# Attention stage of the feed-forward block: the probability-times-value accumulation split into two key halves over four PSUM quadrants, drained per head pair and summed by a fold matmul

A Trainium2 kernel in raw Bass, reviewed for correctness before it was run.

## The reference

~~~python
import numpy as np
import jax
import jax.numpy as jnp
def _softmax(x, axis=-1):
    return jax.nn.softmax(x, axis=axis)
def _gelu(x):
    return jax.nn.gelu(x, approximate=True)
def _silu(x):
    return jax.nn.silu(x)
def _sigmoid(x):
    return jax.nn.sigmoid(x)
def _layernorm(x, axis=-1, eps=1e-05):
    m = jnp.mean(x, axis=axis, keepdims=True)
    v = jnp.var(x, axis=axis, keepdims=True)
    return (x - m) / jnp.sqrt(v + eps)
def _scatter_add(tgt, idx, src, axis=0):
    return tgt.at[idx].add(src)
def _segment_sum(src, seg, n):
    return jax.ops.segment_sum(src, seg, n)
kernel_name = 'mk_prb_d1_jaxref_r2_1eebad'
def setup_inputs(seed: int=0):
    np.random.seed(seed)
    _w = jnp.asarray
    def _L0_attn_setup():
        import jax, jax.numpy as jnp
        import numpy as np
        N_HEADS = 16
        SEG = 64
        EPS = 1e-06
        def _sigma(x):
            return jax.nn.elu(x) + 1.0
        def _infini_attention(x, W_q, W_k, W_v, W_o, beta_param):
            B, T, D = x.shape
            H = N_HEADS
            dk = D // H
            assert T % SEG == 0
            S = T // SEG
            def proj(W):
                y = (x @ W.T).reshape(B, T, H, dk).transpose(0, 2, 1, 3)
                return y.reshape(B, H, S, SEG, dk).transpose(2, 0, 1, 3, 4)
            Qs, Ks, Vs = (proj(W_q), proj(W_k), proj(W_v))
            beta = jax.nn.sigmoid(beta_param).reshape(1, H, 1, 1)
            causal = jnp.triu(jnp.ones((SEG, SEG), dtype=bool), k=1)
            inv_sqrt_dk = 1.0 / jnp.sqrt(jnp.asarray(dk, x.dtype))
            M0 = jnp.zeros((B, H, dk, dk), dtype=x.dtype)
            z0 = jnp.zeros((B, H, dk), dtype=x.dtype)
            def step(carry, qkv):
                M, z = carry
                q, k, v = qkv
                sq = _sigma(q)
                denom_q = jnp.sum(sq * z[:, :, None, :], axis=-1, keepdims=True) + EPS
                A_mem = jnp.matmul(sq, M) / denom_q
                scores = jnp.matmul(q, jnp.swapaxes(k, -2, -1)) * inv_sqrt_dk
                scores = jnp.where(causal, -jnp.inf, scores)
                A_dot = jnp.matmul(jax.nn.softmax(scores, axis=-1), v)
                A_s = beta * A_mem + (1.0 - beta) * A_dot
                sk = _sigma(k)
                denom_k = jnp.sum(sk * z[:, :, None, :], axis=-1, keepdims=True) + EPS
                V_prev = jnp.matmul(sk, M) / denom_k
                M_new = M + jnp.einsum('bhtk,bhtv->bhkv', sk, v - V_prev)
                z_new = z + jnp.sum(sk, axis=-2)
                return ((M_new, z_new), A_s)
            (M, z), outs = jax.lax.scan(step, (M0, z0), (Qs, Ks, Vs))
            out = outs.transpose(1, 3, 0, 2, 4).reshape(B, S * SEG, H, dk)
            out = outs.transpose(1, 2, 0, 3, 4).reshape(B, H, T, dk)
            out = out.transpose(0, 2, 1, 3).reshape(B, T, D)
            out = out @ W_o.T
            return (out, M.mean(0), z.mean(0))
        def _reference_tuple_inner(x, W_q, W_k, W_v, W_o, beta_param):
            return _infini_attention(x, W_q, W_k, W_v, W_o, beta_param)
        key = jax.random.key(seed)
        kx, kq, kk, kv, ko = jax.random.split(key, 5)
        B, T, D = (4, 2048, 512)
        scale = D ** (-0.5)
        return {'x': jax.random.normal(kx, (B, T, D), dtype=jnp.float32), 'W_q': jax.random.normal(kq, (D, D), dtype=jnp.float32) * scale, 'W_k': jax.random.normal(kk, (D, D), dtype=jnp.float32) * scale, 'W_v': jax.random.normal(kv, (D, D), dtype=jnp.float32) * scale, 'W_o': jax.random.normal(ko, (D, D), dtype=jnp.float32) * scale, 'beta_param': jnp.zeros((N_HEADS,), dtype=jnp.float32)}
    _L0_attn_in = _L0_attn_setup()
    def _L0_ffn_setup():
        import jax, jax.numpy as jnp
        import numpy as np
        B, S, D, H, F = (4, 2048, 512, 16, 2048)
        CAP = 0.125
        ROPE_BASE = 10000.0
        def rmsnorm(x, g):
            return x * jax.lax.rsqrt(jnp.mean(x * x, -1, keepdims=True) + 1e-06) * g
        def rope(t, pos):
            hd = t.shape[-1]
            inv = 1.0 / ROPE_BASE ** (jnp.arange(0, hd, 2, dtype=jnp.float32) / hd)
            f = pos[:, None, :, None].astype(jnp.float32) * inv
            emb = jnp.concatenate([f, f], axis=-1)
            cos, sin = (jnp.cos(emb), jnp.sin(emb))
            rot = jnp.concatenate([-t[..., hd // 2:], t[..., :hd // 2]], axis=-1)
            return t * cos + rot * sin
        key = jax.random.key(seed)
        ks = jax.random.split(key, 9)
        scale = 0.02
        x = jax.random.normal(ks[0], (B, S, D), jnp.float32)
        causal = jnp.where(jnp.tril(jnp.ones((S, S), bool)), 0.0, -1000000000.0).astype(jnp.float32)
        attention_mask = jnp.broadcast_to(causal[None, None], (B, 1, S, S))
        position_ids = jnp.broadcast_to(jnp.arange(S, dtype=jnp.int32), (B, S))
        return {'x': x, 'attention_mask': attention_mask, 'position_ids': position_ids, 'router_w': jax.random.normal(ks[1], (D, 1), jnp.float32) * scale, 'router_b': jnp.zeros((1,), jnp.float32), 'wq': jax.random.normal(ks[2], (D, D), jnp.float32) * scale, 'wk': jax.random.normal(ks[3], (D, D), jnp.float32) * scale, 'wv': jax.random.normal(ks[4], (D, D), jnp.float32) * scale, 'wo': jax.random.normal(ks[5], (D, D), jnp.float32) * scale, 'w1': jax.random.normal(ks[6], (D, F), jnp.float32) * scale, 'w2': jax.random.normal(ks[7], (F, D), jnp.float32) * scale, 'ln1': jnp.ones((D,), jnp.float32), 'ln2': jnp.ones((D,), jnp.float32)}
    _L0_ffn_in = _L0_ffn_setup()
    _d = {'L0_attn_x': _L0_attn_in['x'], 'L0_attn_W_q': _L0_attn_in['W_q'], 'L0_attn_W_k': _L0_attn_in['W_k'], 'L0_attn_W_v': _L0_attn_in['W_v'], 'L0_attn_W_o': _L0_attn_in['W_o'], 'L0_attn_beta_param': _L0_attn_in['beta_param'], 'L0_ffn_attention_mask': _L0_ffn_in['attention_mask'], 'L0_ffn_position_ids': _L0_ffn_in['position_ids'], 'L0_ffn_router_w': _L0_ffn_in['router_w'], 'L0_ffn_router_b': _L0_ffn_in['router_b'], 'L0_ffn_wq': _L0_ffn_in['wq'], 'L0_ffn_wk': _L0_ffn_in['wk'], 'L0_ffn_wv': _L0_ffn_in['wv'], 'L0_ffn_wo': _L0_ffn_in['wo'], 'L0_ffn_w1': _L0_ffn_in['w1'], 'L0_ffn_w2': _L0_ffn_in['w2'], 'L0_ffn_ln1': _L0_ffn_in['ln1'], 'L0_ffn_ln2': _L0_ffn_in['ln2']}
    _x0 = _d['L0_attn_x']
    _d['L0_attn_x'] = jax.random.normal(jax.random.fold_in(jax.random.key(seed), 1), (1, 8192, 512), dtype=_x0.dtype)
    del _x0
    return _d
def reference(L0_attn_x, L0_attn_W_q, L0_attn_W_k, L0_attn_W_v, L0_attn_W_o, L0_attn_beta_param, L0_ffn_attention_mask, L0_ffn_position_ids, L0_ffn_router_w, L0_ffn_router_b, L0_ffn_wq, L0_ffn_wk, L0_ffn_wv, L0_ffn_wo, L0_ffn_w1, L0_ffn_w2, L0_ffn_ln1, L0_ffn_ln2):
    def _L0_attn_ref(x, W_q, W_k, W_v, W_o, beta_param):
        import jax, jax.numpy as jnp
        import numpy as np
        N_HEADS = 16
        SEG = 64
        EPS = 1e-06
        def _sigma(x):
            return jax.nn.elu(x) + 1.0
        def _infini_attention(x, W_q, W_k, W_v, W_o, beta_param):
            B, T, D = x.shape
            H = N_HEADS
            dk = D // H
            assert T % SEG == 0
            S = T // SEG
            def proj(W):
                y = (x @ W.T).reshape(B, T, H, dk).transpose(0, 2, 1, 3)
                return y.reshape(B, H, S, SEG, dk).transpose(2, 0, 1, 3, 4)
            Qs, Ks, Vs = (proj(W_q), proj(W_k), proj(W_v))
            beta = jax.nn.sigmoid(beta_param).reshape(1, H, 1, 1)
            causal = jnp.triu(jnp.ones((SEG, SEG), dtype=bool), k=1)
            inv_sqrt_dk = 1.0 / jnp.sqrt(jnp.asarray(dk, x.dtype))
            M0 = jnp.zeros((B, H, dk, dk), dtype=x.dtype)
            z0 = jnp.zeros((B, H, dk), dtype=x.dtype)
            def step(carry, qkv):
                M, z = carry
                q, k, v = qkv
                sq = _sigma(q)
                denom_q = jnp.sum(sq * z[:, :, None, :], axis=-1, keepdims=True) + EPS
                A_mem = jnp.matmul(sq, M) / denom_q
                scores = jnp.matmul(q, jnp.swapaxes(k, -2, -1)) * inv_sqrt_dk
                scores = jnp.where(causal, -jnp.inf, scores)
                A_dot = jnp.matmul(jax.nn.softmax(scores, axis=-1), v)
                A_s = beta * A_mem + (1.0 - beta) * A_dot
                sk = _sigma(k)
                denom_k = jnp.sum(sk * z[:, :, None, :], axis=-1, keepdims=True) + EPS
                V_prev = jnp.matmul(sk, M) / denom_k
                M_new = M + jnp.einsum('bhtk,bhtv->bhkv', sk, v - V_prev)
                z_new = z + jnp.sum(sk, axis=-2)
                return ((M_new, z_new), A_s)
            (M, z), outs = jax.lax.scan(step, (M0, z0), (Qs, Ks, Vs))
            out = outs.transpose(1, 3, 0, 2, 4).reshape(B, S * SEG, H, dk)
            out = outs.transpose(1, 2, 0, 3, 4).reshape(B, H, T, dk)
            out = out.transpose(0, 2, 1, 3).reshape(B, T, D)
            out = out @ W_o.T
            return (out, M.mean(0), z.mean(0))
        def _reference_tuple_inner(x, W_q, W_k, W_v, W_o, beta_param):
            return _infini_attention(x, W_q, W_k, W_v, W_o, beta_param)
        return _reference_tuple_inner(x, W_q, W_k, W_v, W_o, beta_param)[0]
    def _L0_ffn_ref(x, attention_mask, position_ids, router_w, router_b, wq, wk, wv, wo, w1, w2, ln1, ln2):
        import jax, jax.numpy as jnp
        import numpy as np
        B, S, D, H, F = (4, 2048, 512, 16, 2048)
        CAP = 0.125
        ROPE_BASE = 10000.0
        def rmsnorm(x, g):
            return x * jax.lax.rsqrt(jnp.mean(x * x, -1, keepdims=True) + 1e-06) * g
        def rope(t, pos):
            hd = t.shape[-1]
            inv = 1.0 / ROPE_BASE ** (jnp.arange(0, hd, 2, dtype=jnp.float32) / hd)
            f = pos[:, None, :, None].astype(jnp.float32) * inv
            emb = jnp.concatenate([f, f], axis=-1)
            cos, sin = (jnp.cos(emb), jnp.sin(emb))
            rot = jnp.concatenate([-t[..., hd // 2:], t[..., :hd // 2]], axis=-1)
            return t * cos + rot * sin
        b, s, d = x.shape
        hd = d // H
        weights = (x @ router_w)[..., 0] + router_b[0]
        k = int(CAP * s)
        topv, topi = jax.lax.top_k(weights, k)
        thr = topv[:, -1]
        sel_mask = (weights > thr[:, None]).astype(x.dtype)
        kc = k - 1
        sel_idx = jnp.sort(topi[:, :kc], axis=1)
        bidx = jnp.arange(b)[:, None]
        x_sel = x[bidx, sel_idx]
        pos_sel = position_ids[bidx, sel_idx]
        w_sel = weights[bidx, sel_idx]
        m = attention_mask[:, 0]
        m_sel = m[bidx[:, :, None], sel_idx[:, :, None], sel_idx[:, None, :]]
        hn = rmsnorm(x_sel, ln1)
        def heads(t):
            return t.reshape(b, kc, H, hd).transpose(0, 2, 1, 3)
        q = rope(heads(hn @ wq), pos_sel)
        kk = rope(heads(hn @ wk), pos_sel)
        v = heads(hn @ wv)
        sc = jnp.einsum('bhqd,bhkd->bhqk', q, kk) / np.sqrt(hd).astype(np.float32)
        sc = sc + m_sel[:, None]
        a = jax.nn.softmax(sc, axis=-1)
        o = jnp.einsum('bhqk,bhkd->bhqd', a, v).transpose(0, 2, 1, 3).reshape(b, kc, d) @ wo
        x1 = x_sel + o
        x2 = x1 + jax.nn.gelu(rmsnorm(x1, ln2) @ w1) @ w2
        proc = x2 * w_sel[..., None]
        out = jnp.zeros_like(x).at[bidx, sel_idx].set(proc)
        return out + x * (1.0 - sel_mask)[..., None]
    x = L0_attn_x
    xn = _layernorm(x, axis=-1)
    x = x + _L0_attn_ref(xn, L0_attn_W_q, L0_attn_W_k, L0_attn_W_v, L0_attn_W_o, L0_attn_beta_param) + _L0_ffn_ref(xn, L0_ffn_attention_mask, L0_ffn_position_ids, L0_ffn_router_w, L0_ffn_router_b, L0_ffn_wq, L0_ffn_wk, L0_ffn_wv, L0_ffn_wo, L0_ffn_w1, L0_ffn_w2, L0_ffn_ln1, L0_ffn_ln2)
    return x
_drawn_inputs = setup_inputs
def setup_inputs(seed=0):
    import zlib
    import numpy as np
    out = dict(_drawn_inputs(seed))
    spreads = {'L0_attn_beta_param': (0.0, 2.0), 'L0_ffn_ln1': (1.0, 0.6), 'L0_ffn_ln2': (1.0, 0.6)}
    factors = {'L0_ffn_wq': 8.0, 'L0_ffn_wk': 8.0, 'L0_ffn_wv': 4.283, 'L0_ffn_wo': 4.417}
    for name, (base, spread) in spreads.items():
        noise = np.random.default_rng([zlib.crc32(name.encode()), seed]).standard_normal(out[name].shape)
        drawn = base * np.exp(spread * noise) if base else spread * noise
        out[name] = jnp.asarray(drawn.astype(out[name].dtype))
    for name, factor in factors.items():
        out[name] = (out[name] * factor).astype(out[name].dtype)
    return out
~~~

## The kernel before

This version passed the check below.

Parts that the change does not touch are left out, as marked.

~~~python
from contextlib import ExitStack
import numpy as np
import concourse.bass as bass
from concourse import mybir
F32 = mybir.dt.float32
F32R = mybir.dt.float32r
BF16 = mybir.dt.bfloat16
I32 = mybir.dt.int32
U32 = mybir.dt.uint32
ALU = mybir.AluOpType
ACT = mybir.ActivationFunctionType
AX = mybir.AxisListType
def alone(eng, sem):
    eng.sem_inc(sem, 1)
P = 128
NEG = -1.0e30
MAGIC = 1597463007.0
def bc(t, n):
    return t.rearrange("p (m o) -> p m o", o=1).broadcast_to([t.shape[0], t.shape[1], n])
def bm(t, m):
    return t.rearrange("p (o n) -> p o n", o=1).broadcast_to([t.shape[0], m, t.shape[1]])
def infini_attention(nc, x, wqT, wkT, wvT, woT, beta, router_w, router_b, out, wcol):
    T, D = x.shape
    H = beta.shape[1]
    DK = D // H
    SEG = 64
    G = D // P
    J = P // DK
    TILES = 2
    SEGS = 4
    BT = TILES * P
    NB = T // BT
    VW = DK + 1
    SCALE = float(DK) ** -0.5
    with ExitStack() as ctx:
        def sb(name, shape, dt=F32):
            return ctx.enter_context(nc.sbuf_tensor(name, shape, dt))
        def sem(name):
            return ctx.enter_context(nc.semaphore(name))
# ... lines 40 to 65 left out
        QT = sb("QT", [P, 2, G, BT])
        KT = sb("KT", [P, 2, G, BT])
        SQT = sb("SQT", [P, 2, G, BT])
        SKT = sb("SKT", [P, G, BT])
        ET = sb("ET", [P, 2, 2, BT])
        RT = sb("RT", [P, 2, 2, BT])
        SK = sb("SK", [P, 2, TILES, D])
        DV = sb("DV", [P, 2, TILES, 2, H, VW])
        VS = sb("VS", [P, 2, TILES, H, VW])
        ksum = sb("ksum", [P, G, SEGS])
        Z = sb("Z", [P, 2, SEGS + 1, G])
        Zbd = sb("Zbd", [P, 2, G, 32])
        DT = sb("DT", [P, 512])
# ... lines 79 to 83 left out
        PT = sb("PT", [P, G, 2 * P])
# ... lines 85 to 89 left out
        AT = (sb("AT_high", [P, G, P], F32R), sb("AT_low", [P, G, P], F32R))
        outt = sb("outt", [P, 2, D])
        NA = sb("NA", [P, 2, G, DK])
        M = sb("M", [P, 2, G, DK])
        Mbd = sb("Mbd", [P, 2, G, P])
        proj = [ctx.enter_context(nc.psum_tensor(f"proj{i}", [P, 512], F32)) for i in range(2)]
        S = ctx.enter_context(nc.psum_tensor("S", [P, J, 512], F32))
        AB = ctx.enter_context(nc.psum_tensor("AB", [P, 2, G, 2, DK], F32))
        AM = ctx.enter_context(nc.psum_tensor("AM", [P, 512], F32))
# ... lines 99 to 138 left out
        ORDER = (["AST1", "OUT1", "KT0", "KT1", "V1", "SK1", "DEN", "DNT", "OUT0"],
                 ["QT0", "QT1", "AST0", "V0", "SK0", "XT0", "XT1"])
        FIRST = (["XF1", "QT1", "KT1", "V1", "SK1", "DEN", "DNT"],
# ... lines 142 to 176 left out
        PAIRS = NB // 2 - 1
# ... lines 178 to 181 left out
        def _(sp):
# ... lines 183 to 193 left out
            def store(h, n, a, name):
# ... lines 195 to 197 left out
                sp.sem_inc(s_of, 1)
            def half(m, p, first=False, ln=True, stage1=True):
                if ln:
                    sp.wait_ge(s_xu, m + 1)
# ... lines 202 to 288 left out
        def _(act):
# ... lines 290 to 324 left out
            def a_t(h, a):
                bank, _ = got(act, f"AST{a}", h)
                copy(AT[0][:, :, :], bank[:, :].rearrange("p (g t) -> p g t", g=G)).then_inc(s_ah, 1)
            def half(m, p, first=False, ln=True, stage1=True):
                pn = 1 - p
                prob(m, 0)
# ... lines 331 to 385 left out
        def _(dve):
# ... lines 387 to 460 left out
            def reciprocals(pn):
                N = 2 * TILES * H
# ... lines 463 to 486 left out
            def softmax_part(m, a):
                dve.wait_ge(s_pv, m * 2 + (a + 1))
                dve.wait_ge(s_as, m * 2 + a + 1)
                O = S[:, :, a * 256:a * 256 + G * VW].rearrange("p j (g d) -> p j g d", g=G)
# ... lines 491 to 505 left out
            def router(p, col):
# ... lines 507 to 509 left out
                link(dve.tensor_copy(col, wt[:, :]))
            def half(m, i, p, first=False, ln=True, stage1=True):
                pn = 1 - p
                n2 = (m + 1) * 2 if stage1 else None
# ... lines 514 to 612 left out
        def _(pe):
# ... lines 614 to 623 left out
            PARTS = ((0, 0), (0, 1), (1, 0))
            def feature(m, name, w, k, before=None, half=None):
                if before is not None:
                    for x in (0, 1):
# ... lines 628 to 729 left out
            def pv(m, mh, p, a, gs):
# ... lines 731 to 745 left out
                if gs[-1] == G - 1:
                    ins.then_inc(s_pv, 1)
            def as_transposes(h, n, a):
                pe.wait_ge(s_as, n + 2)
                bank, full = take(pe, f"AST{a}", h)
                for g in range(G):
                    ins = pe.transpose(bank[:, g * P:g * P + P], As[:, g * P:g * P + P], ident[:, :])
                ins.then_inc(full, 1)
            def out_proj(h, a):
# ... lines 755 to 760 left out
                ins.then_inc(full, 1)
            def half(m, mh, p, first=False, ln=True, stage1=True):
                pn = 1 - p
                n = m + 1 if stage1 else None
                n2 = (m + 1) * 2 if stage1 else None
                if stage1:
                    feature(m, "QT", wq, 0, ("XT", None if m == 0 else m - 1), half=0)
                if not first:
                    as_transposes(m, m * 2 - 1, 1)
# ... lines 770 to 843 left out
            scores(0, 0, 1)
            half(0, 0, 0, first=True)
            half(1, 0, 1)
            for i in range(1, PAIRS):
# ... lines 848 to 853 left out
def select_tokens(nc, w, thr, idx, K, weights, rows, l1, ident, inv, freq):
    NT = w.shape[1]
    N = P * NT
    Q = K // P
    BIG = 65536.0
    KNEG = float(N - K + 1)
    ROUND = 12582912.0
    STEPS = [(28, 7)] + [(s, 15) for s in range(24, -1, -4)]
    PART = 16
    PARTS = NT // PART
    with ExitStack() as ctx:
        def sb(name, shape, dt=F32):
            return ctx.enter_context(nc.sbuf_tensor(name, shape, dt))
        def sem(name):
            return ctx.enter_context(nc.semaphore(name))
        onesP = sb("onesP", [P, P])
        before = sb("before", [P, P])
        oneT = sb("oneT", [P, NT])
        laneu = sb("laneu", [P, P], U32)
# ... lines 873 to 906 left out
        pc = ctx.enter_context(nc.psum_tensor("pc", [P, 512], F32))
        pp = ctx.enter_context(nc.psum_tensor("pp", [P, 512], F32))
        pt = ctx.enter_context(nc.psum_tensor("pt", [P, 512], F32))
        pl = ctx.enter_context(nc.psum_tensor("pl", [P, 512], F32))
# ... lines 911 to 926 left out
        def _(pool):
# ... lines 928 to 932 left out
            for n, (s, _) in enumerate(STEPS):
                pool.memset(weight[:, n, :], float(2 ** s))
            pool.memset(before[:, :], 1.0).then_inc(s_k0, 1)
            pool.wait_ge(s_k0, 1)
            pool.affine_select(out=before[:, :], in_=before[:, :], compare_op=ALU.is_gt, fill=0.0,
                               base=0, pattern=[[1, P]], channel_multiplier=-1).then_inc(s_k, 1)
            pool.wait_ge(s_k, 1)
            for c in range(len(freq)):
                pool.memset(inv[:, c:c + 1], float(freq[c]))
            pool.memset(ident[:, :], 0.0).then_inc(s_diag, 1)
            pool.wait_ge(s_diag, 1)
            pool.affine_select(out=ident[:, :], in_=ident[:, :], compare_op=ALU.not_equal, fill=1.0,
                               base=0, pattern=[[-1, P]], channel_multiplier=1)
        @block.sync
# ... lines 947 to 953 left out
        def _(act):
            act.wait_ge(s_rows, 16 * len(rows))
            for n, (raw, high, _) in enumerate(weights):
                act.wait_ge(s_wd[n], 16)
                for c in range(raw.shape[1]):
                    act.activation(raw[:, c, :], raw[:, c, :], ACT.Copy, scale=l1[:, c:c + 1]).then_inc(s_scaled, 1)
                act.wait_ge(s_scaled, (n + 1) * raw.shape[1])
                act.activation(high[:, :, :], raw, ACT.Copy).then_inc(s_high, 1)
            act.wait_ge(s_high, len(weights))
        @block.tensor
        def _(pe):
            pe.wait_ge(s_k, 1)
            def total(n, c):
                pe.wait_ge(s_cnt, n + 1)
                pe.matmul(pc[:, 0:c], onesP[:, :], cnt[:, 0:c], start=True, stop=True).then_inc(s_tot, 1)
            total(0, 2)
            for n, (_, c) in enumerate(STEPS):
                total(n + 1, c)
            total(len(STEPS) + 1, 2)
            for n, x in enumerate((eq, chosen)):
                pe.wait_ge(s_x, n + 1)
                pe.matmul(pp[:, 0:NT], before[:, :], x[:, :], start=True, stop=True)
                pe.matmul(pt[:, 0:NT], onesP[:, :], x[:, :], start=True, stop=True).then_inc(s_pre, 1)
            for c in range(PARTS):
                pe.wait_ge(s_line, c + 1)
# ... lines 979 to 984 left out
        def _(dve):
# ... lines 986 to 1057 left out
            link(dve.tensor_copy(idx[:, :], entry[:, :]))
def rsqrt(dve, link, y, v, t, steps=4, guess=True):
    if guess:
        link(dve.tensor_scalar(y.bitcast(I32), v.bitcast(I32), -0.5, MAGIC, ALU.mult, ALU.add))
# ... lines 1062 to 1065 left out
def feed_forward(nc, x, maskT, positions, router_w, router_b, wq_d, wk_d, wv_d, wo_d, w1_d, w2_d, ln1, ln2,
                 w, thr, idx, out, cols_dram):
    D = x.shape[1]
    F = w1_d.shape[1]
    C = maskT.shape[0]
    H, DK = 16, 32
    Q = idx.shape[1]
    K = Q * P
    G = D // P
    J = P // DK
    CC = C // P
    FC = F // P
    HF = DK // 2
    INV = 1.0 / np.sqrt(np.float32(DK))
    freq = (np.float32(1.0) / np.float32(10000.0) ** (np.arange(0, DK, 2, dtype=np.float32) / np.float32(DK)))
    TWO_PI = 2.0 * np.pi
# ... lines 1082 to 1084 left out
    ROUND = 12582912.0
    PI = float(np.nextafter(np.float32(np.pi), np.float32(0)))
    with ExitStack() as ctx:
        def sb(name, shape, dt=F32, c=ctx):
            return c.enter_context(nc.sbuf_tensor(name, shape, dt))
        def sem(name, c=ctx):
            return c.enter_context(nc.semaphore(name))
        ident = sb("ident2", [P, P])
        xs = sb("xs", [P, Q, D])
        nab = sb("nab", [P, Q])
# ... lines 1095 to 1105 left out
        KS = sb("KS", [P, H, K], F32R, c=mid)
        V = sb("V2", [P, Q, D], c=mid)
        with ExitStack() as c1:
# ... lines 1109 to 1115 left out
            KEY, QUERY, VALUE = 0, 1, 2
            select_tokens(nc, w, thr, idx, K,
                          [(raw[n], high[n], d) for n, d in ((KEY, wk_d), (QUERY, wq_d), (VALUE, wv_d))],
                          [(l1[:, :], ln1),
                           (l2[:, :], ln2.broadcast_to([P, D])),
                           (rw[:, :], router_w.rearrange("d a -> a d").broadcast_to([P, D])),
                           (rb[:, :], router_b.broadcast_to([P, 1]))],
                          l1, ident, inv, freq)
            mcol = x1T[:, 0:2, :]
            mrow = x1T[:, 2:4, :]
# ... lines 1126 to 1147 left out
            bank = [c1.enter_context(nc.psum_tensor(f"fb{i}", [P, 512], F32)) for i in range(6)]
            tb = [c1.enter_context(nc.psum_tensor(f"ft{i}", [P, 512], F32)) for i in range(2)]
# ... lines 1150 to 1171 left out
            FIRST = 2
            EARLY = (slice(0, FIRST), slice(FIRST, Q))
            GROUPS = (slice(0, 2), slice(2, 4), slice(4, Q))
            UNITS = 2 * Q
# ... lines 1176 to 1190 left out
            def _(pool):
# ... lines 1192 to 1194 left out
                def places(q):
                    pool.indirect_dma_start(pos[:, q:q + 1], None, positions,
                                            bass.IndirectOffsetOnAxis(ap=cidx[:, q:q + 1], axis=0))\
                        .then_inc(s_pos[0 if q < FIRST else 1], 16)
                for q in range(FIRST):
                    rows(q)
# ... lines 1201 to 1218 left out
            def _(act):
                def masks(t, place):
# ... lines 1221 to 1224 left out
                    for e in range(2):
                        n = 2 * u + e
                        act.wait_ge(s_mt, n + 1)
                        if u >= 2 and e == 0:
                            act.wait_ge(s_mw[hh], 16 * (u // 2))
                        act.activation(mcol[:, hh, e * 512:e * 512 + 512], tb[n % 2][:, :], ACT.Copy).then_inc(s_mc, 1)
                def high_h(t):
                    act.wait_ge(s_ht, t + 1)
                    if t > 0:
                        act.wait_ge(s_q, 3 * t)
                    act.activation(hnT[0][:, :, :], bank[0][:, :].rearrange("p (g k) -> p g k", g=G), ACT.Copy)\
                       .then_inc(s_hh, 1)
                def waves(n):
# ... lines 1238 to 1241 left out
                def stacks(t, gs):
                    cols = slice(t * P, t * P + P)
                    for g in gs:
                        act.wait_ge(s_rt, G * t + g + 1)
                        act.activation(KS[:, 4 * g:4 * g + 4, cols],
                                       bank[4 + g % 2][:, :].rearrange("p (h k) -> p h k", h=4), ACT.Copy)\
                           .then_inc(s_kt, 1)
                high_h(0)
                waves(0)
                for t in range(Q):
                    masks(t, 0)
                    act.wait_ge(s_r, 2 * t + 1)
                    if t > 0:
                        act.wait_ge(s_rt, G * t)
                    act.activation(kst[:, :, 0:4:2, :], stacked(krow[:, :]), ACT.Copy).then_inc(s_kh, 1)
                    masks(t, 1)
                    if t + 1 < Q:
                        high_h(t + 1)
                    act.wait_ge(s_q, 3 * t + 3)
                    act.activation(V[:, t, :], bank[3][:, :], ACT.Copy).then_inc(s_vc, 1)
                    stacks(t, (0, 1))
                    masks(t, 2)
# ... lines 1264 to 1267 left out
            def _(dve):
# ... lines 1269 to 1328 left out
                def turned(t, n):
                    u = 0 if n == QUERY else 1
                    dve.wait_ge(s_q, 3 * t + n + 1)
                    dve.wait_ge(s_r, 2 * t + n)
# ... lines 1333 to 1338 left out
                    link(dve.tensor_tensor(q4[:, :, 1, :], b4[:, :, 0, :], bm(sins[:, u, t, :], H), ALU.mult))
                    dve.tensor_tensor(qrow[:, t, :] if n == QUERY else krow[:, :], qa[:, :], qb[:, :],
                                      ALU.add).then_inc(s_r, 1)
                link(dve.tensor_scalar(cidx[:, :], idx[:, :], float(C - 1), None, ALU.min))
# ... lines 1343 to 1384 left out
            def _(pe):
                PARTS = ((0, 0), (1, 0), (0, 1))
                def masks(t, place):
# ... lines 1388 to 1391 left out
                    for e in range(2):
# ... lines 1393 to 1395 left out
                        for c in range(4):
                            o = (4 * e + c) * P
                            ins = pe.transpose(tb[n % 2][:, c * P:c * P + P], mrow[:, u % 2, o:o + P], ident[:, :])
                        ins.then_inc(s_mt, 1)
                def turn_h(t):
# ... lines 1401 to 1403 left out
                    for g in range(G):
                        ins = pe.transpose(bank[0][:, g * P:g * P + P], hn[:, g * P:g * P + P], ident[:, :])
                    ins.then_inc(s_ht, 1)
                def project(t, n):
# ... lines 1408 to 1413 left out
                    for m, (hx, hw) in enumerate(PARTS):
                        w_ = low[n] if hw else high[n]
                        if t == 0 and hw:
                            pe.wait_ge(s_low, n + 1)
# ... lines 1418 to 1421 left out
                def stacks(t, gs):
                    pe.wait_ge(s_kl, t + 1)
                    for g in gs:
# ... lines 1425 to 1427 left out
                        for j in range(4):
                            h = 4 * g + j
                            ins = pe.transpose(bank[4 + g % 2][:, j * P:j * P + P],
                                               kst[:, h, :, :].rearrange("p u d -> p (u d)").bitcast(F32), ident[:, :])
                        ins.then_inc(s_rt, 1)
                turn_h(0)
# ... lines 1434 to 1442 left out
                    masks(t, 2)
                    stacks(t, (2, 3))
        with ExitStack() as c2_:
            wo = sb("wo2", [P, G, D], c=c2_)
            QS = sb("QS", [P, H, P], F32R, c=c2_)
            qst = sb("qst", [P, H, 4, DK], F32R, c=c2_)
            mc = sb("mc", [P, 2, K], c=c2_)
            Sm = sb("Sm", [P, 4, K], c=c2_)
            mxs = sb("mxs", [P, 4, 2], c=c2_)
            rsum = sb("rsum", [P, 2, H], c=c2_)
            rinv = sb("rinv", [P, H], c=c2_)
            PTs = sb("PTs", [P, 4, Q, P], c=c2_)
            OTs = sb("OTs", [P, G, P], c=c2_)
            On = sb("On", [P, D], c=c2_)
            OnT = sb("OnT", [P, G, P], c=c2_)
            x1c = sb("x1c", [P, D], c=c2_)
            h2 = sb("h2", [P, D], c=c2_)
            m1 = sb("m1", [P, 1], c=c2_)
            v1 = sb("v1", [P, 1], c=c2_)
            r1 = sb("r1", [P, 1], c=c2_)
            t1 = sb("t1", [P, 1], c=c2_)
            Sp = [c2_.enter_context(nc.psum_tensor(f"Sp{i}", [P, 1024], F32)) for i in range(2)]
            Tp = [c2_.enter_context(nc.psum_tensor(f"Tp{i}", [P, 512], F32)) for i in range(2)]
            Op = c2_.enter_context(nc.psum_tensor("Op", [P, 512], F32))
            Wp = c2_.enter_context(nc.psum_tensor("Wp", [P, 512], F32))
# ... lines 1468 to 1479 left out
            s_td = sem("s_td", c2_)
            s_pv = sem("s_pv2", c2_)
            s_oc = sem("s_oc", c2_)
            s_on = sem("s_on", c2_)
            s_or = sem("s_or", c2_)
            s_ot = sem("s_ot", c2_)
            s_otc = sem("s_otc", c2_)
            s_wo = sem("s_wo", c2_)
            s_xc = sem("s_xc", c2_)
            s_h2 = sem("s_h2", c2_)
            s_h2t = sem("s_h2t", c2_)
            s_x1 = sem("s_x1", c2_)
            s_dv = sem("s_dv", c2_)
            KC = K - 1
            HP = H // 2
            def tile(t):
                return slice(t, t + 1) if isinstance(t, int) else bass.ds(t, 1)
            def cols(t):
                return slice(t * P, t * P + P) if isinstance(t, int) else bass.ds(t * P, P)
            block = c2_.enter_context(nc.Block())
            @block.sync
            def _(sp):
                sp.dma_start(wo[:, :, :], wo_d.rearrange("(c p) n -> p c n", p=P)).then_inc(s_w, 16)
            @block.gpsimd
            def _(pool):
                for t in range(Q):
                    if t >= 2:
# ... lines 1507 to 1510 left out
                for b in range(2):
                    pool.wait_ge(s_mg[b], 16 * (Q // 2))
            def q_rows(t):
                return qrow[:, tile(t), :].rearrange("p o (h d) -> p h o d", d=DK).broadcast_to([P, H, 2, DK])
            @block.scalar
            def _(act):
                def take_t(t, h):
                    act.wait_ge(s_t, t * (2 * H) + (2 * h + 1))
                    if t or h >= 2:
                        act.wait_ge(s_pv, t * HP + h // 2)
                    act.activation(PTs[:, h % 4, 0:4, :], Tp[0][:, :].rearrange("p (k q) -> p k q", k=4),
                                   ACT.Copy).then_inc(s_ta, 1)
                def take_o(t, g):
                    act.wait_ge(s_pv, t * HP + (2 * g + 3))
                    act.activation(OTs[:, g, :], Op[:, 0:P], ACT.Copy).then_inc(s_oc, 1)
                def stack(t):
                    act.activation(qst[:, :, 0:2, :], q_rows(t), ACT.Copy).then_inc(s_qh, 1)
                def take_stack(t, g):
                    act.wait_ge(s_qp, t * G + (g + 1))
                    act.activation(QS[:, 4 * g:4 * g + 4, :], Wp[:, :].rearrange("p (h k) -> p h k", h=4),
                                   ACT.Copy).then_inc(s_qs, 1)
                def take_on(t):
                    act.wait_ge(s_ot, t + 1)
                    act.activation(OnT[:, :, :], Wp[:, :].rearrange("p (g k) -> p g k", g=G), ACT.Copy).then_inc(s_otc, 1)
                def take_x1(t):
                    act.wait_ge(s_h2t, t + 1)
                    act.activation(x1T[:, :, cols(t)], Wp[:, :].rearrange("p (g k) -> p g k", g=G),
                                   ACT.Copy).then_inc(s_x1, 1)
                def heads(t, b, before=True, after=True):
                    for h in range(H):
                        act.wait_ge(s_sm, t * H + (h + 2))
                        act.activation(Sm[:, h % 4, 0:KC], Sm[:, h % 4, 0:KC], ACT.Exp, bias=mxs[:, h % 4, 1:2],
                                       accum_out=rsum[:, b, h:h + 1]).then_inc(s_e, 1)
                        if h == 2 and before:
                            take_o(t - 1, G - 1)
                        if h in (6, 10, 14):
                            take_o(t, h // 4 - 1)
                        if h > 0:
                            take_t(t, h - 1)
                        elif before:
                            take_t(t - 1, H - 1)
                        if h == 1 and before and t >= 2:
                            take_x1(t - 2)
                        if h == 6 and before:
                            take_on(t - 1)
                        if h == 3 and after:
                            stack(t + 1)
                        if h in (9, 10, 11, 13) and after:
                            take_stack(t + 1, min(h - 9, 3))
                act.sem_inc(s_ta, 1)
                act.sem_inc(s_oc, 1)
                stack(0)
                for g in range(G):
                    take_stack(0, g)
                heads(0, 0, before=False)
                for t in range(1, Q):
                    heads(t, t % 2, after=t < Q - 1)
                take_t(Q - 1, H - 1)
                take_x1(Q - 2)
                take_o(Q - 1, G - 1)
                take_on(Q - 1)
                take_x1(Q - 1)
            @block.vector
            def _(dve):
                done = [0]
                def link(ins):
                    done[0] += 1
                    ins.then_inc(s_dv, 1)
                    dve.wait_ge(s_dv, done[0])
                def take_t(t, h):
                    dve.wait_ge(s_t, t * (2 * H) + (2 * h + 2))
                    if t or h >= 2:
                        dve.wait_ge(s_pv, t * HP + h // 2)
                    dve.tensor_copy(PTs[:, h % 4, 4:8, :], Tp[1][:, :].rearrange("p (k q) -> p k q", k=4))\
                       .then_inc(s_td, 1)
                def stack(t):
# ... lines 1587 to 1593 left out
                def attention_rows(t):
                    dve.wait_ge(s_on, t + 1)
                    dve.tensor_tensor(On[:, :].rearrange("p (h d) -> p h d", h=H),
                                      Wp[:, :].rearrange("p (h d) -> p h d", h=H), bc(rinv[:, :], DK),
                                      ALU.mult).then_inc(s_or, 1)
                def second_norm(t, step):
                    if step == 0:
                        dve.wait_ge(s_wo, t + 1)
                        link(dve.tensor_tensor(x1c[:, :], Wp[:, :], xs[:, tile(t), :].rearrange("p o d -> p (o d)"),
                                               ALU.add))
                        dve.tensor_copy(xs2[:, tile(t), :].rearrange("p o d -> p (o d)"), x1c[:, :]).then_inc(s_xc, 1)
# ... lines 1605 to 1609 left out
                    elif step < 4:
                        rsqrt(dve, link, r1[:, :], v1[:, :], t1[:, :], 2, False)
                    else:
                        dve.scalar_tensor_tensor(out=h2[:, :], in0=x1c[:, :], scalar=r1[:, 0:1], in1=l2[:, :],
                                                 op0=ALU.mult, op1=ALU.mult).then_inc(s_h2, 1)
                def keep(q):
                    link(dve.tensor_scalar(xs[:, q, :], xs[:, q, :], nab[:, q:q + 1], None, ALU.mult))
                    link(dve.scalar_tensor_tensor(out=xs[:, q, :], in0=xs2[:, q, :], scalar=wsel[:, q:q + 1],
                                                  in1=xs[:, q, :], op0=ALU.mult, op1=ALU.add))
                def heads(t, th, b, before=True, after=True):
                    dve.wait_ge(s_mg[b], th * 16 + 16)
                    for h in range(H):
                        dve.wait_ge(s_s, t * H + (h + 1))
                        if before or h >= 4:
                            dve.wait_ge(s_t, t * (2 * H) + 2 * (h - 3))
                        alone(dve, s_alone)
# ... lines 1626 to 1629 left out
                        if h > 1:
                            take_t(t, h - 2)
                        elif before:
                            take_t(t - 1, H - 2 + h)
                            if h == 1:
                                weights(t - 1, 1 - b)
                        if h == 4 and before:
                            attention_rows(t - 1)
                        if 8 <= h < 13 and before:
                            second_norm(t - 1, h - 8)
                        if h == 5 and after:
                            stack(t + 1)
                        if not after and (h < Q - 2 or h == 13):
                            keep(min(h, Q - 2))
                dve.sem_inc(s_sm, 1)
                dve.sem_inc(s_td, 1)
                dve.memset(Sm[:, :, KC:K], 0.0)
                stack(0)
                heads(0, 0, 0, before=False)
                for t in range(1, Q):
                    heads(t, t // 2, t % 2, after=t < Q - 1)
                take_t(Q - 1, H - 2)
                take_t(Q - 1, H - 1)
                weights(Q - 1, 1)
                attention_rows(Q - 1)
                for step in range(5):
                    second_norm(Q - 1, step)
                keep(Q - 1)
            @block.tensor
            def _(pe):
                def score(t, h):
# ... lines 1661 to 1663 left out
                    for u in range(2):
                        ins = pe.matmul(Sp[h % 2][:, u * 512:u * 512 + 512], QS[:, h, :],
                                        KS[:, h, u * 512:u * 512 + 512], start=True, stop=True)
                    ins.then_inc(s_s, 1)
                def turn_p(t, h):
                    pe.wait_ge(s_e, t * H + (h + 1))
                    pe.wait_ge(s_ta, t * H + (h + 1))
                    for k in range(4):
                        ins = pe.transpose(Tp[0][:, k * P:k * P + P], Sm[:, h % 4, k * P:k * P + P], ident[:, :])
                    ins.then_inc(s_t, 1)
                    pe.wait_ge(s_td, t * H + (h + 1))
                    for k in range(4, 8):
                        ins = pe.transpose(Tp[1][:, (k - 4) * P:(k - 4) * P + P],
                                           Sm[:, h % 4, k * P:k * P + P], ident[:, :])
                    ins.then_inc(s_t, 1)
                def values(t, pair):
                    g = pair // 2
                    pe.wait_ge(s_ta, t * H + (2 * pair + 3))
                    pe.wait_ge(s_td, t * H + (2 * pair + 3))
                    if pair % 2 == 0:
                        pe.wait_ge(s_oc, t * G + (g + 1))
                    for k in range(Q):
                        n = P if k < Q - 1 else P - 1
                        for e in range(2):
                            h = 2 * pair + e
                            j = h % 4
                            ins = pe.matmul(Op[DK * j:DK * j + DK, 0:P], V[0:n, k, h * DK:h * DK + DK],
                                            PTs[0:n, j, k, :], start=k == 0, stop=k == Q - 1)
                    ins.then_inc(s_pv, 1)
                def back(t):
                    pe.wait_ge(s_oc, t * G + (G + 1))
                    if t:
                        pe.wait_ge(s_x1, t)
                    for g in range(G):
                        ins = pe.transpose(Wp[:, g * P:g * P + P], OTs[:, g, :], ident[:, :])
                    ins.then_inc(s_on, 1)
                def again(t):
                    pe.wait_ge(s_or, t + 1)
                    for g in range(G):
                        ins = pe.transpose(Wp[:, g * P:g * P + P], On[:, g * P:g * P + P], ident[:, :])
                    ins.then_inc(s_ot, 1)
                def project(t):
                    pe.wait_ge(s_otc, t + 1)
                    for g in range(G):
                        ins = pe.matmul(Wp[:, :], OnT[:, g, :], wo[:, g, :], start=g == 0, stop=g == G - 1)
                    ins.then_inc(s_wo, 1)
                def norm_t(t, stacks=False):
# ... lines 1711 to 1713 left out
                    for g in range(G):
                        ins = pe.transpose(Wp[:, g * P:g * P + P], h2[:, g * P:g * P + P], ident[:, :])
                    ins.then_inc(s_h2t, 1)
                def stack(t, g, first=False):
                    if g == 0:
                        pe.wait_ge(s_ql, t + 1)
                        if not first:
                            pe.wait_ge(s_xc, t - 1)
                    else:
                        pe.wait_ge(s_qs, t * G + g)
                    for j in range(4):
                        ins = pe.transpose(Wp[:, j * P:j * P + P],
                                           qst[:, 4 * g + j, :, :].rearrange("p u d -> p (u d)").bitcast(F32),
                                           ident[:, :])
                    ins.then_inc(s_qp, 1)
                def heads(t, before=True, after=True):
                    for h in range(H):
                        if h + 2 < H:
# ... lines 1732 to 1734 left out
                        if h > 0:
                            turn_p(t, h - 1)
                        elif before:
                            turn_p(t - 1, H - 1)
                        if h % 2 and h > 1:
                            values(t, (h - 3) // 2)
                        elif h == 1 and before:
                            values(t - 1, HP - 1)
                        if before and h == 3:
                            back(t - 1)
                        if before and h == 5:
                            again(t - 1)
                        if before and h == 7:
                            project(t - 1)
                        if after and h in (9, 10, 11, 13):
                            stack(t + 1, min(h - 9, 3), first=not before)
                        if before and h == 15:
                            norm_t(t - 1, after)
                pe.sem_inc(s_pv, 1)
                for g in range(G):
                    stack(0, g, first=True)
                score(0, 0)
                score(0, 1)
                pe.wait_ge(s_w, 16)
                heads(0, before=False)
                for t in range(1, Q):
                    heads(t, after=t < Q - 1)
                turn_p(Q - 1, H - 1)
                values(Q - 1, HP - 1)
                back(Q - 1)
                again(Q - 1)
                project(Q - 1)
                norm_t(Q - 1)
        mid.close()
        mlp(nc, xs, xs2, x1T, wsel, w1_d, w2_d, idx, out)
def mlp(nc, rest, fin, x1T, wsel, w1_d, w2_d, idx, out):
    Q = rest.shape[1]
    D = rest.shape[2]
    F = w1_d.shape[1]
    K = Q * P
    G = D // P
    FC = F // P
    NT = 2 * P
    U = K // NT
    QU = NT // P
    PAIRS = FC // 2
    PARTS = ((0, 0), (0, 1), (1, 0))
    with ExitStack() as ctx:
        def sb(name, shape, dt=F32):
            return ctx.enter_context(nc.sbuf_tensor(name, shape, dt))
        def sem(name):
            return ctx.enter_context(nc.semaphore(name))
# ... lines 1787 to 1791 left out
        hb = [ctx.enter_context(nc.psum_tensor(f"hb{i}", [P, 2 * NT], F32)) for i in range(4)]
        yb = [ctx.enter_context(nc.psum_tensor(f"yb{i}", [P, D], F32)) for i in range(4)]
        SLOTS = 4
# ... lines 1795 to 1820 left out
        def place(n):
            o = (n % SLOTS) * 2
            raw = fin[:, o:o + 2, :]
            c = sources[n][0][0].shape[1]
            return raw if c == 2 else raw.rearrange("p a n -> p (a n)").rearrange("p (c n) -> p c n", c=c)
        block = ctx.enter_context(nc.Block())
        @block.sync
# ... lines 1828 to 1870 left out
        def _(act):
            def high(n):
                act.wait_ge(s_wd[n % SLOTS], 16 * (n // SLOTS + 1))
                act.activation(sources[n][0][0], place(n), ACT.Copy).then_inc(s_wh, 1)
            def high_x(u):
                if u > 0:
                    act.wait_ge(s_h, u * PAIRS)
                act.activation(xT[0][:, :, :], x1T[:, :, u * NT:u * NT + NT], ACT.Copy).then_inc(s_xh, 1)
            high_x(0)
            high(0)
# ... lines 1881 to 1935 left out
        def _(pool):
# ... lines 1937 to 1942 left out
            for q in range(Q):
# ... lines 1944 to 1946 left out
                pool.indirect_dma_start(out, bass.IndirectOffsetOnAxis(ap=idx[:, q:q + 1], axis=0),
                                        fin[:, q, :], None).then_inc(s_o if q > 0 else s_o0, 16)
            pool.wait_ge(s_o, 16 * (Q - 1))
def build(nc, x, wqT, wkT, wvT, woT, beta, maskT, positions, router_w, router_b, wq, wk, wv, wo, w1, w2, ln1, ln2,
          out):
    T = x.shape[0]
    K = T // 8
    cols_dram = nc.dram_tensor("mask_columns", [maskT.shape[0], K], F32, kind="Internal").ap()
    with ExitStack() as ctx:
        w = ctx.enter_context(nc.sbuf_tensor("w", [P, T // P], F32))
        thr = ctx.enter_context(nc.sbuf_tensor("thr", [P, 1], F32))
        idx = ctx.enter_context(nc.sbuf_tensor("idx", [P, K // P], U32))
# ... lines 1959 to 1961 left out
def kernel(**inputs):
# ... lines 1963 to 1981 left out
    args = [nc.dram_tensor(k, v.shape, _mybir.dt.from_np(v.dtype), kind="ExternalInput").ap()
            for k, v in arrays.items()]
    rows = arrays["in_x"].shape
    args.append(nc.dram_tensor("out_rows", rows, F32, kind="ExternalOutput").ap())
# ... lines 1986 to 1989 left out
~~~

## The change

The change makes each head pair's value product use all four 32-column tiles of the tensor engine: two heads times two halves of the keys, as four accumulation groups in the four quadrants of `Op`. ScalarE copies `Op` out once per pair into a wider `OTs`. The `back` step then replaces its four transposes by eight matmuls against `fold`, two identities stacked, which transpose and add the two key halves at once. Semaphore counts on `s_oc` and the schedule of `take_o` move from one drain per group of four heads to one per pair.

~~~diff
--- before.py
+++ after.py
@@ -1451,9 +1451,11 @@
             mxs = sb("mxs", [P, 4, 2], c=c2_)
             rsum = sb("rsum", [P, 2, H], c=c2_)
             rinv = sb("rinv", [P, H], c=c2_)
             PTs = sb("PTs", [P, 4, Q, P], c=c2_)
-            OTs = sb("OTs", [P, G, P], c=c2_)
+            HP = H // 2
+            OTs = sb("OTs", [P, HP, P], c=c2_)
+            fold = sb("fold", [P, 2 * DK], c=c2_)
             On = sb("On", [P, D], c=c2_)
             OnT = sb("OnT", [P, G, P], c=c2_)
             x1c = sb("x1c", [P, D], c=c2_)
             h2 = sb("h2", [P, D], c=c2_)
@@ -1489,10 +1491,10 @@
             s_h2 = sem("s_h2", c2_)
             s_h2t = sem("s_h2t", c2_)
             s_x1 = sem("s_x1", c2_)
             s_dv = sem("s_dv", c2_)
+            s_fold = sem("s_fold", c2_)
             KC = K - 1
-            HP = H // 2
             def tile(t):
                 return slice(t, t + 1) if isinstance(t, int) else bass.ds(t, 1)
             def cols(t):
                 return slice(t * P, t * P + P) if isinstance(t, int) else bass.ds(t * P, P)
@@ -1519,11 +1521,11 @@
                     if t or h >= 2:
                         act.wait_ge(s_pv, t * HP + h // 2)
                     act.activation(PTs[:, h % 4, 0:4, :], Tp[0][:, :].rearrange("p (k q) -> p k q", k=4),
                                    ACT.Copy).then_inc(s_ta, 1)
-                def take_o(t, g):
-                    act.wait_ge(s_pv, t * HP + (2 * g + 3))
-                    act.activation(OTs[:, g, :], Op[:, 0:P], ACT.Copy).then_inc(s_oc, 1)
+                def take_o(t, pair):
+                    act.wait_ge(s_pv, t * HP + (pair + 2))
+                    act.activation(OTs[:, pair, :], Op[:, 0:P], ACT.Copy).then_inc(s_oc, 1)
                 def stack(t):
                     act.activation(qst[:, :, 0:2, :], q_rows(t), ACT.Copy).then_inc(s_qh, 1)
                 def take_stack(t, g):
                     act.wait_ge(s_qp, t * G + (g + 1))
@@ -1540,12 +1542,12 @@
                     for h in range(H):
                         act.wait_ge(s_sm, t * H + (h + 2))
                         act.activation(Sm[:, h % 4, 0:KC], Sm[:, h % 4, 0:KC], ACT.Exp, bias=mxs[:, h % 4, 1:2],
                                        accum_out=rsum[:, b, h:h + 1]).then_inc(s_e, 1)
-                        if h == 2 and before:
-                            take_o(t - 1, G - 1)
-                        if h in (6, 10, 14):
-                            take_o(t, h // 4 - 1)
+                        if h in (0, 2) and before:
+                            take_o(t - 1, HP - 2 + h // 2)
+                        if h >= 4 and h % 2 == 0:
+                            take_o(t, (h - 4) // 2)
                         if h > 0:
                             take_t(t, h - 1)
                         elif before:
                             take_t(t - 1, H - 1)
@@ -1566,9 +1568,10 @@
                 for t in range(1, Q):
                     heads(t, t % 2, after=t < Q - 1)
                 take_t(Q - 1, H - 1)
                 take_x1(Q - 2)
-                take_o(Q - 1, G - 1)
+                take_o(Q - 1, HP - 2)
+                take_o(Q - 1, HP - 1)
                 take_on(Q - 1)
                 take_x1(Q - 1)
             @block.vector
             def _(dve):
@@ -1643,8 +1646,9 @@
                             keep(min(h, Q - 2))
                 dve.sem_inc(s_sm, 1)
                 dve.sem_inc(s_td, 1)
                 dve.memset(Sm[:, :, KC:K], 0.0)
+                dve.tensor_tensor(fold[:, :], ident[:, 0:2 * DK], ident[:, 2 * DK:4 * DK], ALU.add).then_inc(s_fold, 1)
                 stack(0)
                 heads(0, 0, 0, before=False)
                 for t in range(1, Q):
                     heads(t, t // 2, t % 2, after=t < Q - 1)
@@ -1676,27 +1680,28 @@
                         ins = pe.transpose(Tp[1][:, (k - 4) * P:(k - 4) * P + P],
                                            Sm[:, h % 4, k * P:k * P + P], ident[:, :])
                     ins.then_inc(s_t, 1)
                 def values(t, pair):
-                    g = pair // 2
                     pe.wait_ge(s_ta, t * H + (2 * pair + 3))
                     pe.wait_ge(s_td, t * H + (2 * pair + 3))
-                    if pair % 2 == 0:
-                        pe.wait_ge(s_oc, t * G + (g + 1))
-                    for k in range(Q):
-                        n = P if k < Q - 1 else P - 1
-                        for e in range(2):
-                            h = 2 * pair + e
-                            j = h % 4
-                            ins = pe.matmul(Op[DK * j:DK * j + DK, 0:P], V[0:n, k, h * DK:h * DK + DK],
-                                            PTs[0:n, j, k, :], start=k == 0, stop=k == Q - 1)
+                    pe.wait_ge(s_oc, t * HP + (pair + 1))
+                    for i in range(Q // 2):
+                        for half in range(2):
+                            k = half * (Q // 2) + i
+                            n = P if k < Q - 1 else P - 1
+                            for e in range(2):
+                                h = 2 * pair + e
+                                o = (2 * half + e) * DK
+                                ins = pe.matmul(Op[o:o + DK, 0:P], V[0:n, k, h * DK:h * DK + DK],
+                                                PTs[0:n, h % 4, k, :], start=i == 0, stop=i == Q // 2 - 1)
                     ins.then_inc(s_pv, 1)
                 def back(t):
-                    pe.wait_ge(s_oc, t * G + (G + 1))
+                    pe.wait_ge(s_oc, t * HP + (HP + 1))
                     if t:
                         pe.wait_ge(s_x1, t)
-                    for g in range(G):
-                        ins = pe.transpose(Wp[:, g * P:g * P + P], OTs[:, g, :], ident[:, :])
+                    for pair in range(HP):
+                        ins = pe.matmul(Wp[:, pair * 2 * DK:pair * 2 * DK + 2 * DK], OTs[:, pair, :], fold[:, :],
+                                        start=True, stop=True)
                     ins.then_inc(s_on, 1)
                 def again(t):
                     pe.wait_ge(s_or, t + 1)
                     for g in range(G):
@@ -1755,8 +1760,9 @@
                     stack(0, g, first=True)
                 score(0, 0)
                 score(0, 1)
                 pe.wait_ge(s_w, 16)
+                pe.wait_ge(s_fold, 1)
                 heads(0, before=False)
                 for t in range(1, Q):
                     heads(t, after=t < Q - 1)
                 turn_p(Q - 1, H - 1)
~~~

## The check

The check is the build for the chip, then a run in the instruction-level simulator with its race detector on. The run must end, and the outputs must be finite and agree with the reference within bounds. The ways it can end:

A. it passes
B. a data race: two accesses to the same memory (SBUF, PSUM or DRAM) that nothing orders, a PSUM bank conflict among them
C. a semaphore race: a wait that different increments can meet, or an increment or clear that is not ordered with a wait and can change what the wait sees
D. deadlock or hang: instructions wait on each other for ever, whether the build finds the cycle, the simulator stops, or the run times out
E. NaN or inf turns up in an output or on the way
F. wrong values: finite, but they differ from the reference by more than the check allows
G. a read of memory that was never written or still holds another tile's data, or an access out of bounds
H. the build refuses the kernel: no space, an operand or instruction that the hardware rules do not allow, or a check of the builder such as low-precision accumulation
I. the chip stops the program with an error

## The review, before the run

**Algebra and shapes.** `o = (2 * half + e) * DK` gives partition bases 0, 32, 64 and 96. `fold` has a one at rows c and c+64 of column c, so `back` yields half 0 plus half 1 for column e*32+d. `pair*2*DK` spans 0..511, which is exactly `Wp`'s one bank. The halves cover k = 0..3 and 4..7, and `n = P - 1` still applies at k = 7. Safe.

**PSUM written bits.** The four groups in `Op` sit in different quadrants, and a start clears only bank × quadrant (the Trainium skill, "PSUM — Partial Sum Buffer"), so the interleaved groups do not disturb each other. The eight `start=True, stop=True` matmuls into `Wp` use disjoint columns and never accumulate. All 128 partitions of `Op` are written before the copy. Safe.

**`fold`.** DVE writes it once with `then_inc(s_fold, 1)`. PE waits `s_fold` ≥ 1 before `heads(0)`. DVE has no blocking wait before that write, and `ident` comes from an earlier block. Safe.

**`Op` reuse.** `s_pv` starts at 1, so it is t*8+pair+2 after `values(t, pair)`, which is what `take_o` waits for. `s_oc` also starts at 1, and `values(t, pair)` waits for t*8+pair+1, meaning all earlier drains. Both directions are ordered.

**Progress.** `values(t, pair)` runs at PE step 2·pair+3. It needs ACT's `take_o(t, pair-1)` and `take_t(t, 2·pair+1)`, both in ACT step 2·pair+2. That drain needs only PE step 2·pair+1. Across tiles, `take_o(t-1, 6)` at h = 0 needs PE step 15, and `take_o(t-1, 7)` at h = 2 needs PE step 1. The epilogue drains 6 and then 7 in order. No cycle found.

**`OTs` reuse: the place that deserves least trust.** `back(t-1)` reads `OTs[:, 0..7, :]` on PE at h == 3 of tile t. In that step PE runs `values(t, 0)` first and `back(t - 1)` after it.

ACT overwrites `OTs[:, 0, :]` in `take_o(t, 0)`, now at h = 4. Its only direct wait is `act.wait_ge(s_pv, t * HP + (pair + 2))`, that is t*8+2. `values(t, 0)` satisfies that wait before `back(t-1)` has issued a matmul.

Other edges into ACT step 4 do not help:
- `s_sm` for head 4 comes from DVE, which needs `score(t, 4)` (PE step 2) and `turn_p(t, 0)` (PE step 1).
- `attention_rows(t-1)`, which waits for `s_on`, follows the softmax work in DVE step 4. It does not precede that `s_sm` increment.
- ACT step 3's `take_t(t, 2)` needs `turn_p(t, 2)`, which PE issues before `values(t, 0)`.
- ACT waits for `s_on` nowhere. `take_on(t-1)`, the first ACT wait downstream of `back`, is at h = 6.

In the old code `take_o(t, 0)` waited for t*8+3. That is `values(t, 1)` at PE step 5, after `back(t-1)` in PE order, so the reuse was ordered implicitly. Draining per pair removes that edge for slot 0 only; `take_o(t, 1)` still follows PE step 5. For t = 1, PE reading `OTs[:, 0, :]` for tile 0 and ACT writing tile 1's pair 0 are unordered, and the same holds for every later tile. `back`'s own `s_oc` wait orders earlier writes before the read, not the read before the next write. In time PE probably reads first, so the values may come out right, but a race detector should object.

**SBUF space.** `OTs` grows from 2 to 4 KiB per partition and `fold` adds 256 B. The phase also holds `KS` (64 KiB), `V`, `Sm` and `PTs` (16 KiB each), so space is tight. Not all allocations are shown, so a build refusal cannot be excluded.

**Numerics.** Everything stays fp32, and only the summation order changes.

Chances: A 0.07, B 0.79, C 0.01, D 0.02, E 0.01, F 0.02, G 0.01, H 0.06, I 0.01.

Forecast: B

## The result

The version failed with a data race.

~~~text
RaceCondition: Single-core race (core 0)
WRITE(OTs) without proper synchronization with prior op READ(OTs) which is PE instruction #16259, but this WRITE is only synchronized with PE instructions through #16258.
Prior Instruction I-29769 :  PE Matmult wait:S[s_oc]>=9 out=[dt.float32@Wp_set:[[512, 128], [1, 64]]] in=[dt.float32@fold_set:[[64, 128], [1, 64]], dt.float32@OTs_set:[[1024, 128], [1, 128]]] start_tensor_calc=True stop_tensor_calc=True tile_size=(128, 128) tile_position=(0, 0) 
Current Instruction I-26984 : ACT Activation wait:S[s_pv2]>=10 out=[dt.float32@OTs_set:[[1024, 128], [1, 128]]] in=[dt.float32@Op_set:[[512, 128], [1, 128]], 0, 1, 0] func=ActivationFunctionType.Copy  update:S[s_oc]++1
~~~

## The repair

A later version passed the same check. Against the failing version:

~~~diff
--- before.py
+++ after.py
@@ -1518,18 +1518,20 @@
             def _(act):
                 def take_t(t, h):
                     act.wait_ge(s_t, t * (2 * H) + (2 * h + 1))
                     if t or h >= 2:
                         act.wait_ge(s_pv, t * HP + h // 2)
                     act.activation(PTs[:, h % 4, 0:4, :], Tp[0][:, :].rearrange("p (k q) -> p k q", k=4),
                                    ACT.Copy).then_inc(s_ta, 1)
                 def take_o(t, pair):
                     act.wait_ge(s_pv, t * HP + (pair + 2))
+                    if t and pair == 0:
+                        act.wait_ge(s_on, t)
                     act.activation(OTs[:, pair, :], Op[:, 0:P], ACT.Copy).then_inc(s_oc, 1)
                 def stack(t):
                     act.activation(qst[:, :, 0:2, :], q_rows(t), ACT.Copy).then_inc(s_qh, 1)
                 def take_stack(t, g):
                     act.wait_ge(s_qp, t * G + (g + 1))
                     act.activation(QS[:, 4 * g:4 * g + 4, :], Wp[:, :].rearrange("p (h k) -> p h k", h=4),
                                    ACT.Copy).then_inc(s_qs, 1)
                 def take_on(t):
                     act.wait_ge(s_ot, t + 1)
~~~

## Why

**The fault.** `OTs` has one slot per head pair and is used again for every tile. ScalarE writes slot `pair` in `take_o`, and PE reads all eight slots in `back`. The change draws ScalarE's first write of the next tile forward, to a point where nothing orders it after PE's reads of the previous tile.

In PE's step h == 3 of tile t the code issues `values(t, (h - 3) // 2)`, which is `values(t, 0)`, and then `back(t - 1)`. The changed drain waits only with

`act.wait_ge(s_pv, t * HP + (pair + 2))`

and is called for pair 0 at h = 4, through `if h >= 4 and h % 2 == 0:`.

**The numbers.**
- `s_pv` starts at 1 through `pe.sem_inc(s_pv, 1)`. Tile 0's eight pairs bring it to 9, and `values(1, 0)` brings it to 10.
- `take_o(1, 0)` waits for 1*8 + 0 + 2 = 10. This is the `S[s_pv2]>=10` of the current instruction.
- `back(0)` waits for `s_oc` at 0*8 + 9 = 9. This is the `S[s_oc]>=9` of the prior instruction. `values(1, 0)` waits for 9 as well, but the reported instruction reads `fold` and `OTs`, so it belongs to `back`.

The reported matmul carries the wait, so it is the first of `back(0)`, which reads slot 0. It is PE instruction #16259. The last matmul of `values(1, 0)` stands directly before it. That fits "only synchronized with PE instructions through #16258". The semaphore covers PE up to one instruction short of the read.

`back`'s own wait on `s_oc` orders earlier writes before its reads. It does not order its reads before the next write.

**Why the old code was ordered.** The old `take_o(t, 0)` waited for t*8 + 3, which `values(t, 1)` supplies at PE step 5. That comes after `back(t - 1)` in PE's program order, so the old wait protected `OTs` without naming it. In the new code slot 1 still waits for t*8 + 3. Only slot 0 lost the edge.

**The repair.** It adds two lines:

`if t and pair == 0:`
`act.wait_ge(s_on, t)`

`s_on` rises once per `back`, on its last matmul, so `s_on` ≥ t means that `back(0)` through `back(t - 1)` have finished reading. ScalarE's later drains of the tile follow this wait in its own order. Tile 0 has no earlier reader and is rightly excluded. This is a real ordering edge, so it cures the fault and does not merely silence the check.

It adds no cycle. `back(t - 1)` needs the last drain of tile t-1, which ScalarE does at h = 2 of tile t, and `s_x1` ≥ t-1, which comes from `take_x1(t - 2)` at h = 1. Both precede the new wait at h = 4, and the repaired version ran to its end.

The fold arithmetic, the four quadrant groups in `Op`, the `s_fold` handshake and the `s_oc` counts are untouched by the repair. With them unchanged the repaired version passed.

**Not settled.** The tool reports only tile 1. By the same counts tiles 2 to 7 have the same gap, but no run above lists them. No run shows whether the failing version's values would have been right.

## On a chip

It could do harm: if ScalarE's copy came first, `back` would fold tile t's first head pair into tile t-1's rows, giving finite wrong values with nothing in the code to catch it. The Trainium skill ("Trainium Architecture — The Big Picture") calls unsynchronised access to the same memory by independent engines a real hazard. By the code PE has the head start, since `back`'s waits are already met when `values(t, 0)` ends, so the harm may be rare; no chip run is shown.

## The review in hindsight

The review named the fault and the letter. The deciding step was to ask of `OTs` not only what orders the write before the read, but what orders the read before the next write. It compared the new threshold t*8+2 with the old t*8+3 and placed both against `back(t - 1)` in PE's order. Listing the other edges into ScalarE's step 4 then closed the question.

One statement is inaccurate: "`take_on(t-1)`, the first ACT wait downstream of `back`, is at h = 6". In ScalarE's step 4, directly after `take_o(t, 0)`, `take_t(t, 3)` waits for the first half of `turn_p(t, 3)`, which PE issues in its step 4, after `back(t - 1)`. This does not alter the finding, because `take_o(t, 0)` comes before that wait.

## What to carry to other kernels

When a drain is split into finer steps or moved earlier, recompute for each reused buffer which instruction of the reader the writer's wait now covers. A wait placed for one buffer (`s_pv` for `Op`) may also have been protecting another (`OTs`), and lowering its threshold by one can drop that protection. Check both directions separately, write before read and read before next write, and begin with the first slot written in a new trip. Here the cure was a wait on the semaphore that the reader's last instruction raises, with the count of the previous trip.
